# A change to a kernel

A Trainium2 kernel in raw Bass. Each change is traced through the code before it is run; then its result is given, and at the end why.

## The inputs

From the reference program:

~~~python
kernel_name = 'mk_recurrent_d1_jaxref_r2_0768df'
_drawn_inputs = setup_inputs
def setup_inputs(seed: int=0):
    np.random.seed(seed)
    _w = jnp.asarray
    def _L0_attn_setup():
        import jax, jax.numpy as jnp
        import numpy as np
        B, T, D, R = (8, 1024, 1024, 4)
        key = jax.random.key(seed)
        ks = jax.random.split(key, 9)
        u = jax.random.normal(ks[0], (B, T, D), dtype=jnp.float32)
        a = 3.0 + 0.2 * jax.random.uniform(ks[1], (D,), dtype=jnp.float32)
        b = 0.02 * jax.random.normal(ks[2], (D,), dtype=jnp.float32)
        c = 0.02 * jax.random.normal(ks[3], (D,), dtype=jnp.float32)
        d = 0.02 * jax.random.normal(ks[4], (D,), dtype=jnp.float32)
        gate_w = jax.random.normal(ks[5], (D, D), dtype=jnp.float32) / np.float32(np.sqrt(D))
        gate_b = jnp.zeros((D,), dtype=jnp.float32)
        d_lr_u = 0.02 * jax.random.normal(ks[6], (D, R), dtype=jnp.float32)
        d_lr_v = 0.02 * jax.random.normal(ks[7], (R, D), dtype=jnp.float32)
        return {'u': u, 'a': a, 'b': b, 'c': c, 'd': d, 'gate_w': gate_w, 'gate_b': gate_b, 'd_lr_u': d_lr_u, 'd_lr_v': d_lr_v}
    _L0_attn_in = _L0_attn_setup()
    def _L0_ffn_setup():
        import jax, jax.numpy as jnp
        import numpy as np
        TOP_K = 2
        key = jax.random.key(seed)
        ks = jax.random.split(key, 5)
        B, S, D, INTER, E = (4, 1024, 1024, 1024, 8)
        x = jax.random.normal(ks[0], (B, S, D), dtype=jnp.float32)
        w1 = jax.random.normal(ks[1], (INTER, D), dtype=jnp.float32) * (1.0 / np.sqrt(D))
        w3 = jax.random.normal(ks[2], (INTER, INTER), dtype=jnp.float32) * (1.0 / np.sqrt(INTER))
        w2 = jax.random.normal(ks[3], (D, INTER), dtype=jnp.float32) * (1.0 / np.sqrt(INTER))
        wr = jax.random.normal(ks[4], (E, D), dtype=jnp.float32) * (1.0 / np.sqrt(D))
        return {'x': x, 'w1': w1, 'w3': w3, 'w2': w2, 'wr': wr}
    _L0_ffn_in = _L0_ffn_setup()
    _d = {'L0_attn_u': _L0_attn_in['u'], 'L0_attn_a': _L0_attn_in['a'], 'L0_attn_b': _L0_attn_in['b'], 'L0_attn_c': _L0_attn_in['c'], 'L0_attn_d': _L0_attn_in['d'], 'L0_attn_gate_w': _L0_attn_in['gate_w'], 'L0_attn_gate_b': _L0_attn_in['gate_b'], 'L0_attn_d_lr_u': _L0_attn_in['d_lr_u'], 'L0_attn_d_lr_v': _L0_attn_in['d_lr_v'], 'L0_ffn_w1': _L0_ffn_in['w1'], 'L0_ffn_w3': _L0_ffn_in['w3'], 'L0_ffn_w2': _L0_ffn_in['w2'], 'L0_ffn_wr': _L0_ffn_in['wr']}
    _x0 = _d['L0_attn_u']
    _d['L0_attn_u'] = jax.random.normal(jax.random.fold_in(jax.random.key(seed), 1), (4, 1024, 1024), dtype=_x0.dtype)
    del _x0
    return _d
def setup_inputs(seed=0):
    import zlib
    import numpy as np
    out = dict(_drawn_inputs(seed))
    spreads = {'L0_attn_gate_b': (0.0, 0.8)}
    factors = {'L0_attn_a': 8.0,
     'L0_attn_b': 8.0,
     'L0_attn_c': 8.0,
     'L0_attn_gate_w': 4.385,
     'L0_attn_d_lr_u': 8.0,
     'L0_attn_d_lr_v': 8.0,
     'L0_ffn_w1': 7.842,
     'L0_ffn_w3': 2.955,
     'L0_ffn_wr': 8.0}
    for name, (base, spread) in spreads.items():
        noise = np.random.default_rng([zlib.crc32(name.encode()), seed]).standard_normal(out[name].shape)
        drawn = base * np.exp(spread * noise) if base else spread * noise
        out[name] = jnp.asarray(drawn.astype(out[name].dtype))
    for name, factor in factors.items():
        out[name] = (out[name] * factor).astype(out[name].dtype)
    return out
~~~

## The kernel

This version passes the check below. Parts that the changes do not touch are left out, as marked.

~~~python
from contextlib import ExitStack
import concourse.bass as bass
from concourse import mybir
P = 128
D = 1024
KT = D // P
TOK = 4096
SEQ = 1024
UT = 1024
HT = 512
E = 8
RANK = 4
EPS = 1e-5
Q = 32
NQ = P // Q
QC = D // NQ
NU = 4
GATE = 4
L2 = 5
NN = L2 + NU
BATCH = (1, 2, 0, 3)
RAW = 2
SOURCE = {L2: 2, L2 + 1: 3, L2 + 2: 0, L2 + 3: 1}
FOLDED = tuple(n for n in SOURCE if SOURCE[n] < RAW)
JOBS = [(u, r) for u in (2, 3, 0, 1) for r in range(KT)] + [("wr", 0)]
JOBS += [("w1", r) for r in range(KT)]
PLACES = 9
BANKS = 5
# ... lines 29 to 31 left out
ALU = mybir.AluOpType
ACT = mybir.ActivationFunctionType
AX = mybir.AxisListType
CA, CB, CC, CD, CG, CU, CV, CW, CN = 0, 8, 16, 24, 32, 40, 72, 104, 360
CHAINS = ((0, 1), (2,), (3, 4), (5, 6))
CHAINS0 = ((0, 1), (3,), (2,), (4,), (5, 6))
OUT_OF = {1: (0, 0), 4: (1, 0), 5: (1, 1), 6: (0, 1)}
AT_OF = {v: k for k, v in OUT_OF.items()}
BLK = {"a": (0, 0), "c": (1, 0), "b": (0, 1), "d": (1, 1)}
LO_PLACE = ("l0", "l1", "f", "b", "c", "a", "d")
X_FROM = ("a", "c", "f", "b", "c", "a", "d")
PLACE = (
# ... lines 44 to 56 left out
         p=(7, 42), h2=(8, 42), h3=(0, 43), h4=(2, 43), h5=(8, 44), h6=(5, 44)),
    dict(a=(0, 45), c=(4, 45), h0=(2, 46), l0=(6, 46), b=(8, 47), d=(1, 47), h1=(5, 48), l1=(3, 48), f=(7, ("p", 6)),
         p=(2, 49), h2=(6, 49), h3=(5, 50), h4=(3, 50), h5=(6, 51), h6=(7, 51)),
    dict(a=(5, 52), c=(8, 52), h0=(3, 53), l0=(4, 53), b=(6, 54), d=(0, 54), h1=(7, 55), l1=(1, 55), f=(2, ("p", 7)),
         p=(3, 56), h2=(4, 56), h3=(7, 57), h4=(1, 57), h5=(4, 58), h6=(2, 58)),
)
TAIL, TAIL_AFTER = 7, 59
KEPT = [(n, i) for n in range(L2, NN - 1) for i in (1, 4, 5, 6)]
HOME = (("w", 2, 0, 58), ("w", 2, 1, 58), ("w", 3, 0, 59), ("w", 3, 1, 59), ("x", 6, 0, 59),
        ("w", 4, 0, 60), ("w", 4, 1, 60), ("x", 8, 0, 60), ("x", 1, 0, 60),
        ("w", 5, 0, 61), ("w", 5, 1, 61), ("x", 4, 0, 61))
class Waits:
    def __init__(self, eng):
        self.eng = eng
        self.seen = {}
    def wait_ge(self, sem, value):
        if value > self.seen.get(id(sem), 0):
            self.seen[id(sem)] = value
            self.eng.wait_ge(sem, value)
def counts(*names):
    return {name: k + 1 for k, name in enumerate(names)}
def lo_place(n, i):
    if 1 < n < GATE and i in (2, 5):
        return x_from(n, i)
    return f"l{i}" if n == 0 and i in (2, 3) else LO_PLACE[i]
def x_from(n, i):
    if 1 < n < GATE and i in (2, 5):
        return {2: "a", 5: "f"}[i]
    return "f" if (n, i) == (0, 3) else X_FROM[i]
def chains(n):
    return CHAINS if n else CHAINS0
def order(n):
    return [i for c in chains(n) for i in c]
def rank(n, i):
    return 7 * n + order(n).index(i)
def layer_of(n):
    return 0 if n < GATE else 1 if n == GATE else 2
TILES = [(n, p, j) for n in range(NN) for p in range(7) for j in range(4)]
def tile_of(t):
    n, p, j = TILES[t]
    return n, order(n)[p], j
HI = counts(*((0, i) for i in (2, 4, 5, 6)), *((n, i) for n in range(1, NN) for i in range(7)))
LO = HI
TS = counts(*((0, k) for k in (2, 4, 1)), *((n, k) for n in range(1, NN) for k in (1, 2, 4, 3)))
SS = counts(*((0, k) for k in (1, 2, 4)), *((w, k) for w in (1, 2) for k in (1, 3, 2, 4)))
WH = counts(*((0, p) for p in (4, 2, 5, 6)), *((1, p) for p in range(5)), (2, 0), (1, 5), (2, 1), (1, 6),
            *((2, p) for p in range(2, 7)))
WO = counts(*((0, p) for p in (2, 4, 5, 6)), *((w, p) for w in (1, 2) for p in range(7)))
LN = counts(*((n, b) for n in range(RAW, GATE) for b in "acbd"))
LQ = counts(*((n, b) for n in range(GATE) for b in "acbd"))
FOLD = counts(*((n, b) for n in FOLDED for b in "acbd"))
PH = counts(*((NN - 1, i) for i in (4, 5, 1, 6)))
GX = counts(*((i, j) for i in OUT_OF for j in range(4)))
MV = counts(*(2 * u + h for u in (2, 3, 0, 1) for h in range(2)))
BACK = (counts(*range(RAW, GATE)), counts(*range(RAW, GATE), *((n, h) for n in FOLDED for h in range(2))))
PIECES = {"a": 4, "c": 2}
PART = counts(*((b, k) for b in "ac" for k in range(PIECES[b])))
HALVES = (slice(0, 2), slice(2, 4))
def program(nc, x, xT, xa, wB, w11, w1, wr, w2T, small, out):
# ... lines 116 to 123 left out
    bank, before_in_bank = {}, {}
# ... lines 125 to 133 left out
    xh_d = nc.dram_tensor("xh_d", (2, 2, P, 4, HT), F32).ap()
    H_d = nc.dram_tensor("H_d", (NU, 2, 2, P, 4, HT), F32).ap()
    G_d = nc.dram_tensor("G_d", (NU - 1, 2, 2, P, 4, HT), F32).ap()
    sw_d = nc.dram_tensor("sw_d", (E, 1), F32).ap()
    mv_d = nc.dram_tensor("mv_d", (2 * NU, 2, HT), F32).ap()
    pr_d = nc.dram_tensor("pr_d", (P, RANK), F32).ap()
    with ExitStack() as ctx:
        def sb(name, shape, dt=F32):
            return ctx.enter_context(nc.sbuf_tensor(name, shape, dt))
        def ps(name, shape):
            return ctx.enter_context(nc.psum_tensor(name, shape, F32))
        def sem(name):
            return ctx.enter_context(nc.semaphore(name))
        def both(name):
            with nc.sbuf_tensor(name + "f", [P, 4, HT], F32) as f:
                pass
            return f, sb(name + "r", [P, 4, HT], F32R)
        with nc.sbuf_tensor("w2f", [P, KT, D], F32) as w2f:
            pass
        W = [(both(f"wh{p}"), both(f"wl{p}")) for p in range(7)]
        X = []
        for q in range(PLACES):
            if q == TAIL:
                with nc.sbuf_tensor("tail", [P, 4, HT], F32) as tail:
                    pass
            X.append(both(f"x{q}"))
        s1 = sb("s1", [P, 4, HT])
        u3 = sb("u3", [P, 4, HT])
        rows = sb("rows", [P, 2, D])
        bcs = [sb(f"bc{h}", [P, 2, HT]) for h in range(2)]
        cst = sb("cst", [P, CN])
        L = sb("L", [P, TOK // P, E])
# ... lines 166 to 183 left out
        mvs = sb("mvs", [P, Q])
        def w_f(p, part):
            return W[p][part][0][:, :, :]
        def w_r(p, part):
            return W[p][part][1][:, :, :]
        def w_from(w, p):
            return {0: w_f(2, 1), 1: w_f(6, 1), 2: w_f(6, 0)}.get(p, w_f(p, 1)) if w == 0 else w_f(p, 1)
        def piece(buf, c0, m, n):
            return buf[:, c0:c0 + m * n].rearrange("p (m n) -> p m n", n=n)
        Pz = bcs[0][:, :, :].rearrange("p a n -> p (a n)").rearrange("p (t q) -> p t q", q=Q)
# ... lines 194 to 205 left out
        tb = tail[:, :, :].rearrange("p a n -> p (a n)")
        o32 = [tb[:, c:c + 4 * Q] for c in (0, 4 * Q)]
        y8, x8, fin = tb[:, 512:768], tb[:, 768:1024], tb[:, 1024:1280]
        gate8 = u3[:, 0, 0:QC]
        yt = lg[:, 0:KT * Q].rearrange("p (k e) -> p k e", e=Q)
        main = [ps(f"main{i}", [P, HT]) for i in range(BANKS)]
        lgp = [ps(f"lgp{i}", [P, HT]) for i in range(2)]
        spare = ps("spare", [P, HT])
        acc = [lgp[1], spare]
        s_row = [sem(f"s_row{i}") for i in range(2)]
        s_pl = [sem(f"s_pl{i}") for i in range(PLACES)]
        s_wl = [sem(f"s_wl{i}") for i in range(7)]
        s_cst = sem("s_cst")
        s_po = sem("s_po")
        s_pz = sem("s_pz")
# ... lines 221 to 247 left out
        s_mm = sem("s_mm")
        s_pa = sem("s_pa")
        s_p3 = sem("s_p3")
        s_pv = sem("s_pv")
# ... lines 252 to 257 left out
        s_ph = sem("s_ph")
# ... lines 259 to 274 left out
        s_y = sem("s_y")
        s_yt = sem("s_yt")
        s_ye = sem("s_ye")
        s_w2 = sem("s_w2")
        s_x8 = sem("s_x8")
        s_oz = sem("s_oz")
        s_gl = [sem(f"s_gl{k}") for k in range(len(KEPT))]
        s_ft = sem("s_ft")
        s_fm = sem("s_fm")
        s_fe = sem("s_fe")
        s_fin = sem("s_fin")
        s_cp = sem("s_cp")
        s_out = sem("s_out")
        rows8 = [slice(Q * q, Q * q + E) for q in range(NQ)]
        def job_buf(q):
            return rows[:, q % 2, :]
        def job_loaded(on, q):
            on.wait_ge(s_row[q % 2], 16 * (q // 2 + 1))
        def job_done(on, q):
            on.wait_ge(s_st2, q + 1)
        def part(v, b, k):
            m = 4 // PIECES[b]
            return v[:, k * m:(k + 1) * m, :]
        def xf(n, name):
            return X[PLACE[n][name][0]][0][:, :, :]
        def xr(n, name):
            return X[PLACE[n][name][0]][1][:, :, :]
        def in_group(v, q):
            return v.rearrange("p (j q i) -> p q j i", q=NQ, i=Q)[:, q, :, :]
        def done(g):
            return 4 * (g + 1)
        def vacated(on, n, name):
# ... lines 307 to 319 left out
            else:
                on.wait_ge(s_mm, done(was))
        def raw_in(on, n, b):
            if n == 0 and b in "ac":
                for s in s_x0[b]:
                    on.wait_ge(s, 16)
            elif RAW <= n < GATE:
                on.wait_ge(s_ln, LN[(n, b)])
            elif n in FOLDED:
                on.wait_ge(s_fs, FOLD[(n, b)])
            else:
                loaded_in(on, n, b)
        def loaded_in(on, n, b):
            q, v = loads[(n, b)]
            on.wait_ge(s_pl[q], v)
        def x_in(on, n, i):
            on.wait_ge(s_lo, LO[(n, i)])
        def w_in(on, w, i):
            if w == 0 and i < 2:
                b = "ac"[i]
                on.wait_ge(s_wo0, PART[(b, PIECES[b] - 1)])
            elif w == 0 and i == 3:
                on.wait_ge(s_wz, 2)
            else:
                on.wait_ge(s_wo, WO[(w, i)])
        def part_in(on, b, k):
            on.wait_ge(s_xo0, PART[(b, k)])
            on.wait_ge(s_wo0, PART[(b, k)])
        def mm(n, i, j):
            return 4 * rank(n, i) + j + 1
        def pv(n, i, j):
            return 20 * n + 4 * (i - 2) + j + 1
        def pa(n, i, j):
            return 8 * n + 4 * i + j + 1
        def sl(n, i, j):
            return 12 * (n - RAW) + 4 * (i - 4) + j + 1
        def c_buf(n, i, j):
            if i == 1 and n >= L2:
                return xf(n, "p")[:, j, :]
            if i in (1, 5):
                return u3[:, j, :]
            if i == 6:
                return s1[:, j, :]
            return xf(n, "o")[:, j, :] if n < L2 else xt[:, j, :]
        def c_ready(on, n, i, j):
            if i == 1:
                on.wait_ge(s_pa, pa(n, i, j))
            elif n < RAW:
                on.wait_ge(s_pv, pv(n, i, j))
            else:
                on.wait_ge(s_sl, sl(n, i, j))
        def c_gone(on, n, i, j):
            if n == GATE:
                on.wait_ge(s_gx, GX[(i, j)])
                return
            if n == NN - 1:
                on.wait_ge(s_ph, PH[(n, i)])
                return
            st = n if n < GATE else n - 1
            if i in (1, 5):
                on.wait_ge(s_su[j], 32 * st + (16 if i == 1 else 32))
            elif i == 6:
                on.wait_ge(s_ss[j], 16 * st + 16)
            else:
                on.wait_ge(s_sg[j], 16 * st + 16)
        def kept(k):
            kind, q, part_, _ = HOME[k]
            return w_f(q, part_) if kind == "w" else X[q][0][:, :, :]
        def bank_free(on, n, i, j):
            was = before_in_bank[(n, i, j)]
            if was is None:
                return
            if was[1] < 2:
                on.wait_ge(s_pa, pa(*was))
            elif was[:2] == (0, 3):
                on.wait_ge(s_p3, was[2] + 1)
            else:
                on.wait_ge(s_pv, pv(*was))
        job_at = {at: q for q, at in enumerate(
            [(0, *at) for at in ((3, 3), (4, 1), (4, 3), (5, 0), (5, 2), (6, 0), (6, 1), (6, 3))]
# ... lines 400 to 404 left out
                     (3, 5, 1): 3}
        back_at = {(0, 6, 1): (2, 0), (1, 1, 2): (2, 1), (2, 2, 0): (3, 0), (2, 5, 2): (3, 1)}
        save_at = {(1, 4, 3): "a", (1, 5, 2): "c", (2, 0, 1): "b", (2, 1, 0): "d"}
        ending = [bank[(NN - 1, 6, j)] for j in range(4)]
        FB = [b for b in range(BANKS) if b not in ending][0]
        made8 = [main[FB][:, 0:P], lgp[0][:, 0:P]]
        fb_user = {}
        for t, b in bank.items():
            fb_user[b] = t
        block = ctx.enter_context(nc.Block())
        @block.sync
        def _(eng):
            on = Waits(eng)
            def row(q):
                if q >= 2:
                    job_done(on, q - 2)
                of, r = JOBS[q]
                if of == "wr":
                    src = wr
                elif of == "w1":
                    src = w1[r * P:(r + 1) * P, :]
                else:
                    r0 = BATCH[of] * SEQ + r * P
                    src = x[r0:r0 + P, :]
                eng.dma_start(job_buf(q)[0:E, :] if of == "wr" else job_buf(q), src).then_inc(s_row[q % 2], 16)
            def sums_out():
                job_done(on, JOBS.index(("wr", 0)))
                eng.dma_start(sw_d, wrs[0:E, :]).then_inc(s_sws, 16)
            def sums_back():
                on.wait_ge(s_sws, 16)
                eng.dma_start(sw[:, :], sw_d.rearrange("e o -> (o e)").partition_broadcast(P)).then_inc(s_swl, 16)
            def first_block(b, k):
                src = xa[k] if b == "a" else part(xT[BATCH[0], 1, 0], b, k)
                eng.dma_start(part(xf(0, b), b, k), src).then_inc(s_x0[b][k], 16)
            def first_weights(b, k):
                eng.dma_start(part(w_from(0, 1), b, k), part(wB[0, 0, 1], b, k)).then_inc(s_w0[b][k], 16)
            def weights(w, p, o, k):
                if w:
                    on.wait_ge(s_mm, done(7 * ((GATE, L2)[w - 1] - 1) + p))
                eng.dma_start(w_f(p, 1), wB[w, o - 1, k - 1]).then_inc(s_wl[p], 16)
            def load(n, b):
                kh, h = BLK[b]
# ... lines 447 to 449 left out
                elif n == GATE:
                    on.wait_ge(s_xs["acbd".index(b)], 16)
                    src = xh_d[kh, h]
                else:
# ... lines 454 to 458 left out
            def save(b):
                raw_in(on, RAW, b)
                kh, h = BLK[b]
                eng.dma_start(xh_d[kh, h], xf(RAW, b)).then_inc(s_xs["acbd".index(b)], 16)
            def stats_out(s):
                on.wait_ge(s_mvs, MV[s])
                to = mv_d[s].rearrange("r (t q i) -> q (r t) i", q=NQ, i=Q)
                for q in range(NQ):
                    eng.dma_start(to[q], mvs[Q * q:Q * q + 8, :]).then_inc(s_mvd, 16)
            def stats_back(n, h):
                s = 2 * n + h if n < GATE else 2 * SOURCE[n] + h
                on.wait_ge(s_mvd, 16 * NQ * MV[s])
                if RAW < n < GATE:
                    on.wait_ge(s_ln, LN[(n - 1, "cd"[h])])
# ... lines 473 to 480 left out
            def gated(i, j):
                k = GX[(i, j)] - 1
                if k < 4:
                    job_done(on, len(JOBS) - 1)
                else:
                    on.wait_ge(s_gx, k - 3)
                o, h = OUT_OF[i]
                eng.dma_start(xt[:, k % 4, :], xh_d[o, h, :, j, :]).then_inc(s_xt[k % 4], 16)
            def keep_back(k):
                n, i = KEPT[k]
                o, h = OUT_OF[i]
                on.wait_ge(s_mm, done(HOME[k][3]))
                for j in range(4):
                    c_gone(on, n, i, j)
                eng.dma_start(kept(k), G_d[n - L2, o, h]).then_inc(s_gl[k], 16)
            def parts_out():
                on.wait_ge(s_um, 1)
                eng.dma_start(pr_d, prs[:, :]).then_inc(s_ps, 16)
            def parts_back():
                on.wait_ge(s_ps, 16)
                eng.dma_start(bcs[1][:, 1, :], pr_d.rearrange("p r -> (p r)").partition_broadcast(P)).then_inc(s_at, 16)
            def copy(s):
                r0, r1 = max(E, s * P), (s + 1) * P
                eng.dma_start(out[r0:r1, :], x[r0:r1, :]).then_inc(s_cp, 16)
# ... lines 505 to 516 left out
            for t in range(4, len(TILES)):
# ... lines 518 to 579 left out
                if n == L2 and at == (3, 0):
                    parts_out()
                if n == L2 and at == (3, 3):
                    parts_back()
                if n == NN - 1:
                    if at == (4, 0):
                        for k in range(5):
                            keep_back(k)
                        on.wait_ge(s_oz, 1)
                        for q in range(NQ):
                            eng.dma_start(x8[rows8[q], :], x[0:E, q * QC:(q + 1) * QC]).then_inc(s_x8, 16)
                    if at == (2, 0):
                        on.wait_ge(s_mm, done(7 * (NN - 1) + 1))
                        for r in range(2):
                            eng.dma_start(w2f[:, 4 * r:4 * r + 4, :],
                                          w2T.rearrange("(k p) n -> p k n", p=P)[:, 4 * r:4 * r + 4, :]).then_inc(s_w2, 16)
                    if at == (4, 1):
                        on.wait_ge(s_oz, 1)
                        on.wait_ge(s_yt, 1)
                        for q in range(NQ):
                            for g in range(NQ):
                                eng.dma_start(y8[rows8[q], :].rearrange("e (k c) -> e k c", c=P)[:, :, Q * g:Q * (g + 1)],
                                              yt[rows8[g], 2 * q:2 * q + 2, :]).then_inc(s_ye, 16)
                        for k in range(5, len(KEPT)):
                            keep_back(k)
            on.wait_ge(s_fin, 2)
            for q in range(NQ - 1):
                eng.dma_start(out[0:E, q * QC:(q + 1) * QC], fin[rows8[q], :]).then_inc(s_out, 16)
            on.wait_ge(s_cp, 16 * (TOK // P))
            on.wait_ge(s_out, 16 * NQ)
        @block.gpsimd
        def _(eng):
            on = Waits(eng)
            eng.memset(mhalf[:, :], -0.5).then_inc(s_po, 1)
            eng.iota(iota[:, :], pattern=[[-1, E]], base=E, channel_multiplier=0,
                     allow_small_or_imprecise_dtypes=True).then_inc(s_po, 1)
            eng.memset(mvu[:, :, 8:Q], 0.0).then_inc(s_po, 1)
            count = [3]
            def link(ins):
                count[0] += 1
                ins.then_inc(s_po, 1)
                on.wait_ge(s_po, count[0])
            def deviations(s):
                job_done(on, 4 * MV[s] - 1)
                eng.tensor_scalar(mvu[:, s, 0:4], acs[:, s, 0, :], 1.0 / D, None, ALU.mult)
                link(eng.tensor_scalar(mvu[:, s, 4:8], acs[:, s, 1, :], 1.0 / D, EPS, ALU.mult, ALU.add))
                eng.tensor_tensor(mvu[:, s, 4:8], mvu[:, s, 4:8], mhalf[:, :], ALU.pow).then_inc(s_mv, 1)
            for s in MV:
                deviations(s)
            on.wait_ge(s_ln, LN[(GATE - 1, "d")])
            eng.memset(Pz, 0.0).then_inc(s_pz, 1)
            eng.memset(y[:, :, E:Q], 0.0).then_inc(s_y, 1)
            on.wait_ge(s_mm, done(TAIL_AFTER))
            eng.memset(tb[:, 0:D + QC], 0.0).then_inc(s_oz, 1)
        @block.scalar
        def _(eng):
            on = Waits(eng)
            count = [0]
            def link(ins):
                count[0] += 1
                ins.then_inc(s_ac, 1)
                on.wait_ge(s_ac, count[0])
            on.wait_ge(s_po, 1)
# ... lines 643 to 659 left out
            def first_block(b, k):
                on.wait_ge(s_x0[b][k], 16)
                eng.activation(part(xr(0, "h" + "01"[b == "c"]), b, k), part(xf(0, b), b, k), ACT.Copy).then_inc(s_xh0, 1)
            def first_weights(b, k):
                p = "ac".index(b)
                on.wait_ge(s_w0[b][k], 16)
                if (b, k) == ("a", 0):
                    eng.activation(w_r(0, 0)[:, 0, 2 * P:HT], w_from(0, 0)[:, 0, 2 * P:HT], ACT.Copy).then_inc(s_wh0, 1)
                    return
                eng.activation(part(w_r(p, 0), b, k), part(w_from(0, p), b, k), ACT.Copy).then_inc(s_wh0, 1)
            def high3(e):
                vacated(on, 0, "h3")
                on.wait_ge(s_td, e + 1)
                of = HALVES[e]
                eng.activation(xr(0, "h3")[:, of, :], xf(0, "f")[:, of, :], ACT.Copy).then_inc(s_hq, 1)
            def weights3(e):
                on.wait_ge(s_sd, e + 1)
                of = HALVES[e]
                eng.activation(w_r(3, 0)[:, of, :], w_f(3, 1)[:, of, :], ACT.Copy).then_inc(s_wq, 1)
            def activated(n, b):
                on.wait_ge(s_fd, FOLD[(n, b)])
                eng.activation(xf(n, b), xf(n, b), ACT.Silu, scale=-1.0).then_inc(s_fs, 1)
            def high(n, i):
                vacated(on, n, f"h{i}")
                if i in (0, 1, 6):
                    raw_in(on, n, x_from(n, i))
                else:
                    on.wait_ge(s_t, TS[(n, {2: 2, 3: 3, 4: 4, 5: 1}[i])])
                eng.activation(xr(n, f"h{i}"), xf(n, x_from(n, i)), ACT.Copy).then_inc(s_hi, 1)
            def weights(w, p):
                if p in (0, 1, 4):
                    on.wait_ge(s_wl[p], wloads[(w, p)])
                else:
                    on.wait_ge(s_s, SS[(w, {5: 1, 2: 2, 3: 3, 6: 4}[p])])
                if (w, p) == (0, 6):
                    on.wait_ge(s_wo, WO[(0, 2)])
                eng.activation(w_r(p, 0), w_from(w, p), ACT.Copy).then_inc(s_wh, 1)
            def evict(n, i, j):
                bk = main[bank[(n, i, j)]][:, :]
                if i == 0:
                    on.wait_ge(s_mm, mm(n, i, j))
                    if n:
                        c_gone(on, n - 1, 6, j)
                    eng.activation(s1[:, j, :], bk, ACT.Copy).then_inc(s_pa, 1)
                elif (n, i) == (0, 3):
                    on.wait_ge(s_mm, mm(n, i, j))
                    c_gone(on, 0, 1, j)
                    eng.activation(u3[:, j, :], bk, ACT.Copy).then_inc(s_p3, 1)
                elif i == 1:
                    on.wait_ge(s_mm, mm(n, i, j))
                    if n >= L2:
                        vacated(on, n, "p")
                    elif n:
                        c_gone(on, n - 1, 5, j)
                    if n == GATE:
                        on.wait_ge(s_hb, 1)
                        eng.activation(c_buf(n, i, j), bk, ACT.Tanh, bias=hb[:, j:j + 1], scale=0.5).then_inc(s_pa, 1)
                    elif n < RAW:
                        eng.activation(c_buf(n, i, j), bk, ACT.Copy).then_inc(s_pa, 1)
                    else:
                        eng.activation(c_buf(n, i, j), bk, ACT.Silu).then_inc(s_pa, 1)
                elif i in OUT_OF and n >= RAW:
                    on.wait_ge(s_pv, pv(n, i, j))
                    c, o = c_buf(n, i, j), OUT_OF[i][0]
                    if n == GATE:
                        on.wait_ge(s_hb, 1)
                        eng.activation(c, c, ACT.Tanh, bias=hb[:, 4 * o + j:4 * o + j + 1], scale=0.5).then_inc(s_sl, 1)
                    else:
                        eng.activation(c, c, ACT.Silu).then_inc(s_sl, 1)
            def store(n, i, j):
                if n in (GATE, NN - 1) or i not in OUT_OF:
                    return
                c_ready(on, n, i, j)
                o, h = OUT_OF[i]
                if n > GATE and i == 5:
                    c_gone(on, n, 1, j)
                to = H_d[n, o, h, :, j, :] if n < GATE else G_d[n - L2, o, h, :, j, :]
                eng.dma_start(to, c_buf(n, i, j)).then_inc(s_ss[j] if i == 6 else s_sg[j] if i == 4 else s_su[j], 16)
# ... lines 738 to 840 left out
        def _(eng):
            on = Waits(eng)
            def three(o, sh, sl_, mh, ml, first, last):
                eng.matmul(o, sh, mh, start=first, stop=False, skip_group_check=True)
                eng.matmul(o, sh, ml, start=False, stop=False, skip_group_check=True)
                return eng.matmul(o, sl_, mh, start=False, stop=last, skip_group_check=True)
            def warm(idle, times):
                on.wait_ge(s_one, 1)
                for q in range(times):
                    eng.matmul(idle[:, q % 4 * P:(q % 4 + 1) * P], ones, ones, start=True, stop=True)
            def first_product(k):
# ... lines 852 to 855 left out
                if k == 3:
                    part_in(on, "a", k)
                    for j in range(4):
                        three(out_of[j], wh[:, k, js[j]], wl[:, k, js[j]], xh[:, k, :], xl[:, k, :], False,
                              False).then_inc(s_mm, 1)
                    return
                if k == 0:
# ... lines 863 to 877 left out
            def second_product(k):
                xh, xl = xr(0, "h1"), xr(0, "l1")
                wh, wl = w_r(1, 0), w_r(1, 1)
                part_in(on, "c", k * PIECES["c"] // 4)
                for j in range(4):
                    bank_free(on, 0, 1, j)
                    js = slice(j * P, (j + 1) * P)
                    ins = three(main[bank[(0, 1, j)]][:, :], wh[:, k, js], wl[:, k, js], xh[:, k, :], xl[:, k, :],
                                False, k == 3)
                    if k == 3:
                        ins.then_inc(s_mm, 1)
            def product(n, i, j):
                w = layer_of(n)
# ... lines 891 to 899 left out
                for k in range(4):
# ... lines 901 to 906 left out
                    else:
                        ins = three(o, xh[:, k, js], xl[:, k, js], wh[:, k, :], wl[:, k, :], first, last)
                ins.then_inc(s_mm, 1)
            def logits(n, b):
                kh, h = BLK[b]
                on.wait_ge(s_cst, 16)
                raw_in(on, n, b)
                if n and kh == 0:
                    on.wait_ge(s_rt, 2 * n + h - 1)
                for k in range(4):
                    for q in range(NQ):
                        ins = eng.matmul(lgp[h][Q * q:Q * (q + 1), 0:P].rearrange("p (j i) -> p j i", i=Q),
                                         wr32[:, 4 * kh + k, :], in_group(xf(n, b)[:, k, :], q),
                                         start=(kh == 0 and k == 0), stop=(kh == 1 and k == 3))
                ins.then_inc(s_lq, 1)
            def aggregate(n, i, of):
                o, h = OUT_OF[i]
                on.wait_ge(s_pz, 2)
                on.wait_ge(s_rt, 2 * NU)
                u = SOURCE[n]
                if n < NN - 1:
                    on.wait_ge(s_gl[KEPT.index((n, i))], 16)
                for j in of:
                    if n < NN - 1:
                        c = kept(KEPT.index((n, i)))[:, j, :]
                    else:
                        c_ready(on, n, i, j)
                        c = c_buf(n, i, j)
                    for q in range(NQ):
                        ins = eng.matmul(acc[o][Q * q:Q * (q + 1), 0:P].rearrange("p (k i) -> p k i", i=Q),
                                         Pz[:, 8 * u + 4 * h + j, :], in_group(c, q),
                                         start=(n == L2 and h == 0 and j == 0), stop=(n == NN - 1 and h == 1 and j == 3))
                return ins
            def last_product(o, e):
                on.wait_ge(s_w2, 32)
                on.wait_ge(s_ft, 2 - o)
                on.wait_ge(s_pv, pv(*fb_user[FB]))
                on.wait_ge(s_yt, 1)
                for k in range(4 * o, 4 * o + 4):
                    for q in range(NQ):
                        r = q * QC + P * e
                        ins = eng.matmul(made8[e][Q * q:Q * (q + 1), :], tb[:, Q * k:Q * (k + 1)], w2f[:, k, r:r + P],
                                         start=(k == 4), stop=(k == 3))
                return ins
# ... lines 951 to 961 left out
                    if at == (1, 3):
                        for b in "acbd":
                            logits(0, b)
                if n in (1, 2, 3) and at == (0, 3):
                    for b in "acbd":
                        logits(n, b)
            for n, i in KEPT:
                aggregate(n, i, range(4))
            for i in (4, 5, 1, 6):
                aggregate(NN - 1, i, range(4)).then_inc(s_ph, 1)
            for e in range(2):
                last_product(1, e)
            for e in range(2):
                last_product(0, e).then_inc(s_fm, 1)
        @block.vector
        def _(eng):
            on = Waits(eng)
            count = [0]
            def link(ins):
                count[0] += 1
                ins.then_inc(s_dv, 1)
                on.wait_ge(s_dv, count[0])
            def tt(o, a, b, op):
                return eng.tensor_tensor(o, a, b, op)
            def stats_turned(s):
                on.wait_ge(s_mv, MV[s])
                on.wait_ge(s_po, 3)
                if MV[s] > 1:
                    on.wait_ge(s_mvd, 16 * NQ * (MV[s] - 1))
                eng.transpose(mvs[:, :], mvu[:, s, :]).then_inc(s_mvs, 1)
            def first_block(b, k):
                if (b, k) == ("a", 0):
                    on.wait_ge(s_xd, 1)
                else:
                    on.wait_ge(s_xh0, PART[(b, k)] - 1)
                h = "01"[b == "c"]
                tt(part(xr(0, "l" + h), b, k), part(xf(0, b), b, k), part(xr(0, "h" + h), b, k).bitcast(F32),
                   ALU.subtract).then_inc(s_xo0, 1)
            def first_weights(b, k):
                on.wait_ge(s_wh0, PART[(b, k)])
                if (b, k) == ("a", 0):
                    on.wait_ge(s_wc, 2)
                p = "ac".index(b)
                tt(part(w_r(p, 1), b, k), part(w_from(0, p), b, k), part(w_r(p, 0), b, k).bitcast(F32),
                   ALU.subtract).then_inc(s_wo0, 1)
            def difference(e):
                for b in "bd":
                    raw_in(on, 0, b)
                of = HALVES[e]
                tt(xf(0, "f")[:, of, :], xf(0, "d")[:, of, :], xf(0, "b")[:, of, :], ALU.subtract).then_inc(s_td, 1)
            def low3(e):
                on.wait_ge(s_hq, e + 1)
                vacated(on, 0, "l3")
                of = HALVES[e]
                tt(xr(0, "l3")[:, of, :], xf(0, "f")[:, of, :], xr(0, "h3")[:, of, :].bitcast(F32),
                   ALU.subtract).then_inc(s_lz, 1)
            def weights_difference(e):
                for s in s_w0["a"]:
                    on.wait_ge(s, 16)
                on.wait_ge(s_wl[5], wloads[(0, 5)])
                of = HALVES[e]
                tt(w_f(3, 1)[:, of, :], w_f(2, 1)[:, of, :], w_f(5, 1)[:, of, :], ALU.subtract).then_inc(s_sd, 1)
            def low_weights3(e):
                on.wait_ge(s_wq, e + 1)
                of = HALVES[e]
                tt(w_r(3, 1)[:, of, :], w_f(3, 1)[:, of, :], w_r(3, 0)[:, of, :].bitcast(F32), ALU.subtract).then_inc(s_wz, 1)
            def normalize(n, b):
                h = BLK[b][1]
                loaded_in(on, n, b)
                on.wait_ge(s_bc[h], 16 * BACK[h][n])
                mean, rstd = (bcs[h][:, r, :].unsqueeze(1).to_broadcast([P, 4, HT]) for r in range(2))
                link(tt(xf(n, b), xf(n, b), mean, ALU.subtract))
                tt(xf(n, b), xf(n, b), rstd, ALU.mult).then_inc(s_ln, 1)
            def fold(n, b):
                kh, h = BLK[b]
                v = xf(n, b)
                loaded_in(on, n, b)
                on.wait_ge(s_bc[1], 16 * BACK[1][(n, h)])
                job_done(on, len(JOBS) - 1)
                mean, rstd = bcs[1][:, 0, :], bcs[1][:, 1, :].unsqueeze(1).to_broadcast([P, 4, HT])
                for j in range(4):
                    o = 4 * kh + j
                    ins = eng.scalar_tensor_tensor(v[:, j, :], mean, ws[:, o:o + 1], v[:, j, :], ALU.mult, ALU.subtract)
                link(ins)
                tt(v, v, rstd, ALU.mult).then_inc(s_fd, 1)
# ... lines 1047 to 1063 left out
            def x_sum(n, k):
# ... lines 1065 to 1067 left out
                if (n, k) == (0, 2):
                    raw_in(on, 0, "a")
                    on.wait_ge(s_hq, 2)
                    on.wait_ge(s_lz, 2)
                    tt(f, f, a, ALU.add).then_inc(s_t, 1)
                elif k == 1:
                    raw_in(on, n, "a")
# ... lines 1075 to 1120 left out
                def lo_of(p):
                    return w_f(p, 1)
# ... lines 1123 to 1148 left out
            def low_weights(w, p):
                on.wait_ge(s_wh, WH[(w, p)])
                if p == 2:
                    on.wait_ge(s_s, SS[(w, 4 if w else 2)])
                elif p == 5:
                    on.wait_ge(s_s, SS[(w, 2)])
                elif p == 4:
                    on.wait_ge(s_s, SS[(w, 1)])
                tt(w_r(p, 1), w_from(w, p), w_r(p, 0).bitcast(F32), ALU.subtract).then_inc(s_wo, 1)
            def evict(n, i, j):
                if i < 2 or (n, i) == (0, 3):
                    return
                bk = main[bank[(n, i, j)]][:, :]
                on.wait_ge(s_mm, mm(n, i, j))
                old = s1[:, j, :]
                dst = old
                if i == 2:
                    on.wait_ge(s_pa, pa(n, 0, j))
                elif i == 3:
                    on.wait_ge(s_pv, pv(n, 2, j))
                    if n < L2:
                        c_gone(on, n, 1, j)
                    else:
                        c_gone(on, n - 1, 5, j)
                    dst = u3[:, j, :]
                elif i == 4:
                    if n < L2:
                        vacated(on, n, "o")
                    elif n == L2:
                        on.wait_ge(s_gx, 16)
                    else:
                        c_gone(on, n - 1, 4, j)
                    dst = c_buf(n, 4, j)
                    if n == 0:
                        on.wait_ge(s_pv, pv(0, 3, j))
                        old = u3[:, j, :]
                elif i == 5:
                    old = u3[:, j, :]
                    dst = old
                    on.wait_ge(s_pv, pv(n, 3, j))
                tt(dst, old, bk, ALU.add).then_inc(s_pv, 1)
            def upper(j):
                on.wait_ge(s_p3, j + 1)
                on.wait_ge(s_pv, pv(0, 2, j))
                tt(u3[:, j, :], u3[:, j, :], s1[:, j, :], ALU.add).then_inc(s_pv, 1)
            def gated(i, j):
                k = GX[(i, j)] - 1
# ... lines 1196 to 1203 left out
                if h == 0 and j == 3:
                    link(ins)
                    ins = eng.tensor_scalar(ug8[:, 4 * o:4 * o + 4, :], first8, 0.5, None, ALU.mult)
                ins.then_inc(s_gx, 1)
            def logits_turned(c):
                on.wait_ge(s_lq, 2 * (c + 1))
                on.wait_ge(s_rt, c)
                flat = lg[:, 0:P]
                link(eng.transpose(flat, lgp[c % 2][:, 0:P]))
                eng.tensor_copy(L[:, 4 * c:4 * c + 4, :], flat.rearrange("p (j e) -> p j e", e=Q)[:, :, 0:E]).then_inc(s_rt, 1)
            def logits_normalized():
                on.wait_ge(s_rt, 2 * NU)
                on.wait_ge(s_swl, 16)
                on.wait_ge(s_mv, len(MV))
                for s in range(2 * RAW):
                    of = L[:, 4 * s:4 * s + 4, :]
                    mean, rstd = (mvu[:, s, 4 * e:4 * e + 4].unsqueeze(2).to_broadcast([P, 4, E]) for e in range(2))
                    part_ = piece(lg[:, 0:P], 32 * s, 4, E)
                    link(tt(part_, mean, sw[:, :].unsqueeze(1).to_broadcast([P, 4, E]), ALU.mult))
                    link(tt(of, of, part_, ALU.subtract))
                    link(tt(of, of, rstd, ALU.mult))
            def each(v):
                return v.unsqueeze(2).to_broadcast([P, TOK // P, E])
# ... lines 1227 to 1241 left out
            def shares():
                on.wait_ge(s_th, 1)
                on.wait_ge(s_pz, 1)
                eng.tensor_scalar(g12[:, 0, :], th, 0.5, 0.5, ALU.mult, ALU.add)
                link(eng.tensor_scalar(g12[:, 1, :], th, -0.5, 0.5, ALU.mult, ALU.add))
                tt(chosen[0], chosen[0], each(g12[:, 0, :]), ALU.mult)
                link(tt(chosen[1], chosen[1], each(g12[:, 1, :]), ALU.mult))
                tt(Pz[:, :, 0:E], chosen[0], chosen[1], ALU.add).then_inc(s_pz, 1)
            def mean_of_gated():
                on.wait_ge(s_cst, 16)
                on.wait_ge(s_gx, 16)
                link(tt(um[:, :], us[:, 0, :], us[:, 1, :], ALU.add))
                link(eng.tensor_scalar(um[:, :], um[:, :], 0.5 / SEQ, None, ALU.mult))
                du = cst[:, CU:CU + KT * RANK].rearrange("p (k r) -> p k r", r=RANK)
                link(tt(pr[:, :, :], du, um[:, :].unsqueeze(2).to_broadcast([P, KT, RANK]), ALU.mult))
                eng.tensor_reduce(prs[:, :], pr[:, :, :].rearrange("p k r -> p r k"), AX.X, ALU.add).then_inc(s_um, 1)
            def attention():
                on.wait_ge(s_at, 16)
                link(eng.tensor_reduce(rr[:, :], bcs[1][:, 1, :].rearrange("p (q r) -> p r q", r=RANK), AX.X, ALU.add))
                dv = cst[:, CV:CV + KT * RANK].rearrange("p (k r) -> p k r", r=RANK)
                link(tt(pr[:, :, :], dv, rr[:, :].unsqueeze(1).to_broadcast([P, KT, RANK]), ALU.mult))
                link(eng.tensor_reduce(de[:, :], pr[:, :, :], AX.X, ALU.add))
                link(eng.scalar_tensor_tensor(de[:, :], de[:, :], 1.0 / max(1.0, float(RANK)), cst[:, CD:CD + KT],
                                              ALU.mult, ALU.add))
                on.wait_ge(s_hb, 2)
                link(eng.tensor_copy(Gt[:, :, 0], aa[:, :]))
                for t in range(1, E):
                    link(tt(Gt[:, :, t], Gt[:, :, t - 1], aa[:, :], ALU.mult))
                link(eng.tensor_copy(Gi[:, :, :], Gt[:, :, :]))
                link(eng.tensor_scalar(Gi[:, :, 0], Gt[:, :, 0], 1e-6, None, ALU.max))
                link(eng.reciprocal(Gi[:, :, :], Gi[:, :, :]))
                def col(c0):
                    return cst[:, c0:c0 + KT].unsqueeze(2).to_broadcast([P, KT, E])
                y8s = y[:, :, 0:E]
                link(tt(y8s, ug8[:, :, :], col(CB), ALU.mult))
                link(tt(y8s, y8s, Gi[:, :, :], ALU.mult))
                for t in range(1, E):
                    link(tt(y[:, :, t], y[:, :, t], y[:, :, t - 1], ALU.add))
                link(tt(y8s, y8s, Gt[:, :, :], ALU.mult))
                link(tt(y8s, y8s, col(CC), ALU.mult))
                link(tt(ug8[:, :, :], ug8[:, :, :], de[:, :].unsqueeze(2).to_broadcast([P, KT, E]), ALU.mult))
                link(tt(y8s, y8s, ug8[:, :, :], ALU.add))
                on.wait_ge(s_y, 1)
                eng.transpose(yt[:, :, :].rearrange("p k e -> p (k e)"), y[:, :, :].rearrange("p k e -> p (k e)")).then_inc(s_yt, 1)
            def aggregate_turned(o):
                on.wait_ge(s_ph, PH[(NN - 1, 5 if o else 6)])
                on.wait_ge(s_oz, 1)
                eng.transpose(o32[o], acc[o][:, 0:P]).then_inc(s_ft, 1)
            eng.memset(ones, 1.0).then_inc(s_one, 1)
            on.wait_ge(s_x0["a"][0], 16)
            eng.tensor_copy(part(xr(0, "h0"), "a", 0), part(xf(0, "a"), "a", 0)).then_inc(s_xd, 1)
            on.wait_ge(s_w0["a"][0], 16)
            for q in range(2):
                of = slice(q * P, (q + 1) * P)
# ... lines 1296 to 1436 left out
                if n == L2:
                    if at == (1, 2):
                        mean_of_gated()
                if n == L2 + 1 and at == (1, 1):
                    attention()
            evict(NN - 1, 6, 3)
            aggregate_turned(1)
            aggregate_turned(0)
            on.wait_ge(s_x8, 16 * NQ)
            on.wait_ge(s_ye, 16 * NQ * NQ)
            for e in range(2):
                of = slice(e * P, (e + 1) * P)
                on.wait_ge(s_fe, e + 1)
                link(tt(fin[:, of], gate8[:, of], y8[:, of], ALU.mult))
                tt(fin[:, of], fin[:, of], x8[:, of], ALU.add).then_inc(s_fin, 1)
def kernel(**inputs):
    import numpy as np
# ... lines 1454 to 1457 left out
    def rows(v):
        return np.ascontiguousarray(v.reshape(KT, P, -1).transpose(1, 0, 2).reshape(P, -1))
    def blocks(w):
        return w.reshape(2, HT, 2, 4, P).transpose(0, 2, 4, 3, 1)
# ... lines 1462 to 1475 left out
    args = [nc.dram_tensor(n, a.shape, mybir.dt.from_np(a.dtype), kind="ExternalInput").ap() for n, a in arrays.items()]
    out = nc.dram_tensor("out", (TOK, D), F32, kind="ExternalOutput").ap()
# ... lines 1478 to 1481 left out
~~~

## The check

Each version is built for the chip and then run in the instruction-level simulator with its race detector on. The run must end, and the outputs must be finite and agree with the reference within bounds. A version can fail by a data race, a semaphore race, a deadlock, NaN or inf, wrong values, a read of memory that it has not written, or a refusal by the build. The simulator fills memory that was never written with NaN and refuses most reads of bytes that still belong to an earlier tile. The race detector takes semaphore waits and drains, with what follows from them, as order. Queue order serves between TensorE's matmuls and transposes, except in the row-tile case below; on another engine it does not order a compute instruction's write after an earlier compute instruction's read, whatever the distance. It also counts as data races, when nothing orders them, two engines on one PSUM bank and 32-partition quadrant, reads included; two matmuls from different row tiles of one tiling mode into one bank and quadrant; and two Pool instructions in which different Q7 cores both read or both write the same 16 partitions, the cores being counted from each operand's start partition. A wait on an engine's compute instruction covers its earlier compute instructions. Most reads of SBUF or PSUM bytes last written under another tensor's name are refused, padding included.

## Change 1, to the kernel above

~~~diff
--- before.py
+++ after.py
@@ -60,11 +60,9 @@
     dict(a=(5, 52), c=(8, 52), h0=(3, 53), l0=(4, 53), b=(6, 54), d=(0, 54), h1=(7, 55), l1=(1, 55), f=(2, ("p", 7)),
          p=(3, 56), h2=(4, 56), h3=(7, 57), h4=(1, 57), h5=(4, 58), h6=(2, 58)),
 )
-TAIL, TAIL_AFTER = 7, 59
-KEPT = [(n, i) for n in range(L2, NN - 1) for i in (1, 4, 5, 6)]
-HOME = (("w", 2, 0, 58), ("w", 2, 1, 58), ("w", 3, 0, 59), ("w", 3, 1, 59), ("x", 6, 0, 59),
-        ("w", 4, 0, 60), ("w", 4, 1, 60), ("x", 8, 0, 60), ("x", 1, 0, 60),
-        ("w", 5, 0, 61), ("w", 5, 1, 61), ("x", 4, 0, 61))
+TAIL, TAIL_AFTER = 8, 60
+KEPT = [(n, h) for n in range(L2, NN - 1) for h in range(2)]
+HOME = (("w", 2, 58), ("w", 3, 59), ("x", 6, 59), ("w", 4, 60), ("w", 5, 61), ("x", 4, 61))
 class Waits:
     def __init__(self, eng):
         self.eng = eng
@@ -150,9 +148,18 @@
             return f, sb(name + "r", [P, 4, HT], F32R)
         with nc.sbuf_tensor("w2f", [P, KT, D], F32) as w2f:
             pass
-        W = [(both(f"wh{p}"), both(f"wl{p}")) for p in range(7)]
+        pairs = {}
+        def pair_at(kind, q):
+            if (kind, q) in [home[:2] for home in HOME]:
+                with nc.sbuf_tensor(f"pair{kind}{q}", [P, 2, 4, HT], F32) as pairs[(kind, q)]:
+                    pass
+        W = []
+        for p in range(7):
+            pair_at("w", p)
+            W.append((both(f"wh{p}"), both(f"wl{p}")))
         X = []
         for q in range(PLACES):
+            pair_at("x", q)
             if q == TAIL:
                 with nc.sbuf_tensor("tail", [P, 4, HT], F32) as tail:
                     pass
@@ -211,7 +218,7 @@
         main = [ps(f"main{i}", [P, HT]) for i in range(BANKS)]
         lgp = [ps(f"lgp{i}", [P, HT]) for i in range(2)]
         spare = ps("spare", [P, HT])
-        acc = [lgp[1], spare]
+        acc = [spare[:, o * P:(o + 1) * P] for o in range(2)]
         s_row = [sem(f"s_row{i}") for i in range(2)]
         s_pl = [sem(f"s_pl{i}") for i in range(PLACES)]
         s_wl = [sem(f"s_wl{i}") for i in range(7)]
@@ -383,8 +390,7 @@
             else:
                 on.wait_ge(s_sg[j], 16 * st + 16)
         def kept(k):
-            kind, q, part_, _ = HOME[k]
-            return w_f(q, part_) if kind == "w" else X[q][0][:, :, :]
+            return pairs[HOME[k][:2]][:, :, :, :]
         def bank_free(on, n, i, j):
             was = before_in_bank[(n, i, j)]
             if was is None:
@@ -487,12 +493,12 @@
                 o, h = OUT_OF[i]
                 eng.dma_start(xt[:, k % 4, :], xh_d[o, h, :, j, :]).then_inc(s_xt[k % 4], 16)
             def keep_back(k):
-                n, i = KEPT[k]
-                o, h = OUT_OF[i]
-                on.wait_ge(s_mm, done(HOME[k][3]))
-                for j in range(4):
-                    c_gone(on, n, i, j)
-                eng.dma_start(kept(k), G_d[n - L2, o, h]).then_inc(s_gl[k], 16)
+                n, h = KEPT[k]
+                on.wait_ge(s_mm, done(HOME[k][2]))
+                for o in range(2):
+                    for j in range(4):
+                        c_gone(on, n, AT_OF[(o, h)], j)
+                    eng.dma_start(kept(k)[:, o, :, :], G_d[n - L2, o, h]).then_inc(s_gl[k], 16)
             def parts_out():
                 on.wait_ge(s_um, 1)
                 eng.dma_start(pr_d, prs[:, :]).then_inc(s_ps, 16)
@@ -583,7 +589,7 @@
                     parts_back()
                 if n == NN - 1:
                     if at == (4, 0):
-                        for k in range(5):
+                        for k in range(4):
                             keep_back(k)
                         on.wait_ge(s_oz, 1)
                         for q in range(NQ):
@@ -600,7 +606,7 @@
                             for g in range(NQ):
                                 eng.dma_start(y8[rows8[q], :].rearrange("e (k c) -> e k c", c=P)[:, :, Q * g:Q * (g + 1)],
                                               yt[rows8[g], 2 * q:2 * q + 2, :]).then_inc(s_ye, 16)
-                        for k in range(5, len(KEPT)):
+                        for k in range(4, len(KEPT)):
                             keep_back(k)
             on.wait_ge(s_fin, 2)
             for q in range(NQ - 1):
@@ -919,23 +925,25 @@
                                          wr32[:, 4 * kh + k, :], in_group(xf(n, b)[:, k, :], q),
                                          start=(kh == 0 and k == 0), stop=(kh == 1 and k == 3))
                 ins.then_inc(s_lq, 1)
-            def aggregate(n, i, of):
-                o, h = OUT_OF[i]
+            def aggregate_pair(g):
+                n, h = KEPT[g]
                 on.wait_ge(s_pz, 2)
                 on.wait_ge(s_rt, 2 * NU)
-                u = SOURCE[n]
-                if n < NN - 1:
-                    on.wait_ge(s_gl[KEPT.index((n, i))], 16)
-                for j in of:
-                    if n < NN - 1:
-                        c = kept(KEPT.index((n, i)))[:, j, :]
-                    else:
-                        c_ready(on, n, i, j)
-                        c = c_buf(n, i, j)
+                on.wait_ge(s_gl[g], 32)
+                for j in range(4):
+                    c = kept(g)[:, :, j, :].rearrange("p o (k q i) -> p q o k i", q=NQ, i=Q)
                     for q in range(NQ):
-                        ins = eng.matmul(acc[o][Q * q:Q * (q + 1), 0:P].rearrange("p (k i) -> p k i", i=Q),
-                                         Pz[:, 8 * u + 4 * h + j, :], in_group(c, q),
-                                         start=(n == L2 and h == 0 and j == 0), stop=(n == NN - 1 and h == 1 and j == 3))
+                        eng.matmul(spare[Q * q:Q * (q + 1), 0:2 * P].rearrange("p (o k i) -> p o k i", o=2, i=Q),
+                                   Pz[:, 8 * SOURCE[n] + 4 * h + j, :], c[:, q, :, :, :], start=(g == 0 and j == 0),
+                                   stop=False, skip_group_check=True)
+            def aggregate(n, i):
+                o, h = OUT_OF[i]
+                for j in range(4):
+                    c_ready(on, n, i, j)
+                    for q in range(NQ):
+                        ins = eng.matmul(acc[o][Q * q:Q * (q + 1), :].rearrange("p (k i) -> p k i", i=Q),
+                                         Pz[:, 8 * SOURCE[n] + 4 * h + j, :], in_group(c_buf(n, i, j), q),
+                                         start=False, stop=(i == 6 and j == 3), skip_group_check=True)
                 return ins
             def last_product(o, e):
                 on.wait_ge(s_w2, 32)
@@ -965,10 +973,10 @@
                 if n in (1, 2, 3) and at == (0, 3):
                     for b in "acbd":
                         logits(n, b)
-            for n, i in KEPT:
-                aggregate(n, i, range(4))
+            for g in range(len(KEPT)):
+                aggregate_pair(g)
             for i in (4, 5, 1, 6):
-                aggregate(NN - 1, i, range(4)).then_inc(s_ph, 1)
+                aggregate(NN - 1, i).then_inc(s_ph, 1)
             for e in range(2):
                 last_product(1, e)
             for e in range(2):
@@ -1286,7 +1294,7 @@
             def aggregate_turned(o):
                 on.wait_ge(s_ph, PH[(NN - 1, 5 if o else 6)])
                 on.wait_ge(s_oz, 1)
-                eng.transpose(o32[o], acc[o][:, 0:P]).then_inc(s_ft, 1)
+                eng.transpose(o32[o], acc[o]).then_inc(s_ft, 1)
             eng.memset(ones, 1.0).then_inc(s_one, 1)
             on.wait_ge(s_x0["a"][0], 16)
             eng.tensor_copy(part(xr(0, "h0"), "a", 0), part(xf(0, "a"), "a", 0)).then_inc(s_xd, 1)
~~~

### Trace

1. The hunks in order.
 - `TAIL, TAIL_AFTER` go from 7, 59 to 8, 60. `KEPT` becomes 6 pairs (n, h) and `HOME` 6 pair homes.
 - `pair_at` lays 16 KiB names over W[2..5] and places 4 and 6.
 - `acc` goes from `[lgp[1], spare]` to two 128-column slices of `spare`.
 - `kept(k)` returns the pair tensor.
 - `keep_back` issues two DMAs per pair on one `s_gl[k]`.
 - The sync loop splits the pairs 4 + 2 instead of 5 + 7.
 - `aggregate` is split into `aggregate_pair` (256 columns) and `aggregate` for layer 8 only, with one start per quadrant.
 - The PE tail loops follow the new functions.
 - `aggregate_turned` transposes `acc[o]`.

2. Do the pair names cover only the bytes meant? A pair is 2·4·512·4 = 16384 bytes per partition. `both` keeps 4·512·4 = 8192 bytes, so W[p] (wh, wl) is 16384 and two neighbouring places are 16384. `pair_at("w", 2)` opens and closes just before wh2 is allocated, so it lies on wh2 and wl2. `("x", 6)` lies on places 6 and 7, and `("x", 4)` on 4 and 5. `w2f` is 32 KiB over W[0] and W[1], so it does not meet W[2]. The temporary names end before the lasting ones, so the footprint does not grow.

3. Are the homes free at the ranks given? For n = 8 the order is 0..6, so product i has rank 56 + i.
 - W[2..5] are last used at 58, 59, 60, 61, which `HOME` states.
 - Place 6 holds b, then the low part of i = 3 (`LO_PLACE[3]` is "b"), last used at 59. Place 7 holds h3, also 59. The pair waits for 59.
 - Place 4 holds h5, used at 61. Place 5 holds a, then the low part of i = 5, also 61. The pair waits for 61.
 The vector and scalar users of those tiles come before the PE products through `s_lo`, `s_hi` and the weight counts, so `done(...)` covers them.

4. The tail at place 8: c, then the low part of i = 4, last read by product 60. gpsimd runs `on.wait_ge(s_mm, done(TAIL_AFTER))` with 60 before the memset. Place 7 now belongs to pair ("x", 6), so tail and pair are disjoint. Place 3 ("p"), which the layer-8 aggregate of i = 1 reads, is no home.

5. Can the later `s_oz` block anything? Sync at (4, 0) waits for `done(58)`, `done(59)`, `done(60)`, then `s_oz`. Those depend on PE products up to 4 of layer 8. The layer-8 inputs in `PLACE` are placed after ranks 52 to 54 and the layer-2 weights follow rank 34 to 40, so no load those products need sits behind this wait in the printed lines. Lines 518 to 579 are partly unseen. No cycle shows.

6. `keep_back`: k = 0 is (5, 0), with o = 0 → `AT_OF[(0,0)]` = 1 and o = 1 → 4. For h = 1 they are 6 and 5. Each part waits `c_gone` for its four j before reading G_d. The middle entry k = 3 is (6, 1) and the last, k = 5, is (7, 1) at ("x", 4, 61). Two DMAs raise `s_gl[k]` to 32, and PE waits for 32, the full total. The Trainium skill's DMA page warns that intermediate values prove nothing when two DMAs share a semaphore; 32 is the full total for both, so this is safe.

7. `aggregate_pair` operands: `kept(g)[:, :, j, :]` is [128, 2, 512]. It splits into k = 4, q = 4, i = 32, and `c[:, q]` is [128, 2, 4, 32] = 256 columns with steps 2048, 128, 1. The output is `spare[32q:32q+32, 0:256]`, 1 KiB of a 2 KiB bank. Stationary `Pz[...]` is [128, 32]. Partitions stay in dim 0, and three free dims are within the 4-D pattern. Pz is awaited through `s_pz` 2, the kept bytes through `s_gl`. No refusal follows.

8. Does sharing one bank break accumulation? `start=(g == 0 and j == 0)` occurs once in each quadrant q, over all 256 columns. It clears the bits of that bank and quadrant and sets those columns. All later matmuls have start False, so g = 0 j = 1 through g = 5 j = 3 add. Then `aggregate(8, i)` adds into cols 0:128 or 128:256, whose bits are set. Column tiles in different quadrants of the bank are permitted, and all use the whole row height. The sums are sound. The left-out first PE lines may use `spare` for `warm`, but earlier PE writes precede in queue order.

9. Who reads `spare` while PE still writes it? `PH` counts (8,4) = 1, (8,5) = 2, (8,1) = 3, (8,6) = 4. VectorE runs `aggregate_turned(1)` first, which waits
 `on.wait_ge(s_ph, PH[(NN - 1, 5 if o else 6)])`, that is `s_ph` ≥ 2, then `s_oz` ≥ 1, and does `eng.transpose(o32[o], acc[o])`, reading `spare[:, 128:256]` on all four quadrants. PE after its second increment goes on to `aggregate(8, 1)` and `aggregate(8, 6)`, writing `spare[:, 0:128]` in all four quadrants. Columns differ, but bank and quadrants are the same. Before the change `acc[0]` was `lgp[1]`, a different bank, so the early transpose was harmless.

10. Does some other wait order the two? For i = 1 PE waits only on `s_pa`, raised by ScalarE. For i = 6 it waits `s_sl` for (8, 6, j), which follows `evict(NN - 1, 6, 3)` on VectorE; that comes before the transpose, not after it. PE first waits on `s_ft` in `last_product`, after all aggregates. In the other direction the transpose needs only `s_ph` ≥ 2, while those matmuls lead to 3 and 4. `s_oz` comes from gpsimd after product 60. So neither side orders the other. The Trainium skill's PSUM page states that a TensorE write and a VectorE read on one bank and quadrant collide even at disjoint columns; the check counts it as a data race.

11. Remaining: `aggregate_turned(0)` waits `s_ph` ≥ 4, after all `spare` writes, and is clean. `made8` uses `main[FB]` and `lgp[0]`, neither of which is `spare`.

12. Ranking: the layout, home ranks, DMA counts and accumulation flags all close. The fault is the unordered pair in steps 9 and 10: the transpose of `spare[:, 128:256]` after `s_ph` 2 against the matmuls of i = 1 and 6 into `spare[:, 0:128]`. No wait orders it on any schedule, so the race detector is expected to report a PSUM bank conflict near the end of the run.

Verdict before the run: it fails with a data race (chance of passing: 4 in 100).

### Result

The version failed with a data race.

~~~text
PsumBankConflict: PSUM bank conflict (core 0): DVE READ(spare) and the earlier PE WRITE(spare) both use PSUM bank 7, partitions 0-31, and nothing orders them: the earlier instruction is PE instruction #3429 and engine DVE is only synchronized with PE instructions through #3416.
Prior Instruction I-5391 :  PE Matmult out=[dt.float32@spare_set:[[512, 32], [1, 128]]] in=[dt.float32@x3f_set+1536:[[2048, 128], [128, 4], [1, 32]], dt.float32@bc0_set+352:[[1024, 128], [1, 32]]] start_tensor_calc=False stop_tensor_calc=False tile_size=(128, 32) tile_position=(0, 0) 
Current Instruction I-6718 : DVE StreamTranspose wait:S[s_oz]>=1 out=[dt.float32@tail_set+128:[[2048, 128], [1, 128]]] in=[dt.float32@spare_set+128:[[512, 128], [1, 128]]]  update:S[s_ft]++1
~~~

## Trying a fix

Steps 9 and 10 found this. The DVE transpose reads `spare+128`; PE #3429 is the i = 1, j = 3, q = 0 matmul on `x3f_set+1536`. Its group begins at #3417, so #3416 is the end of i = 5, `s_ph` 2. Both transposes need count 4.

~~~diff
--- before.py
+++ after.py
@@ -1293,5 +1293,5 @@
                 eng.transpose(yt[:, :, :].rearrange("p k e -> p (k e)"), y[:, :, :].rearrange("p k e -> p (k e)")).then_inc(s_yt, 1)
             def aggregate_turned(o):
-                on.wait_ge(s_ph, PH[(NN - 1, 5 if o else 6)])
+                on.wait_ge(s_ph, PH[(NN - 1, 6)])
                 on.wait_ge(s_oz, 1)
                 eng.transpose(o32[o], acc[o]).then_inc(s_ft, 1)
~~~

Count 4 comes from the last matmul into `spare`, so both transposes follow every write to that bank. No deadlock appears: the layer-8 aggregates need only evictions and loads issued without `s_ft`, and `last_product` still sees `o32[1]` made first. The remaining risk is a second fault in the pair homes or in left-out lines, but the layout and counts closed in the trace. Chance of passing: 92 in 100.

The patched version passed the check.

The run confirms the cure: with both transposes behind `s_ph` 4, no PE write to `spare` is left unordered. It also bears out the forecast that no deadlock or hidden second fault shows; the patched version was not run on a chip. The whole change stays. Given up is the overlap in which the transpose of `acc[1]` could run beside the aggregates of i = 1 and 6. No other printed place needs the same mend.

## Why change 1 failed

The rule comes from the check's text and the Trainium skill's PSUM page: VectorE reading and TensorE writing one bank and quadrant, with nothing to order them, conflict even at disjoint columns. Before the change `acc = [lgp[1], spare]` kept the two accumulators in different banks, so the wait on i = 5 sufficed.

A chip would be harmed too when the two accesses overlap: that page measured `PSUM_COLLISION` and wrong reads for this pairing. This kernel on a chip: not run.

The trace in hindsight. The forecast before the failing run was right, and for the real cause. Steps 9 and 10 decided it.

Step 5 is false in "the layer-2 weights follow rank 34 to 40": `done(7 * ((GATE, L2)[w - 1] - 1) + p)` with w = 2 gives 28 + p, so 28 to 34. Its conclusion does not depend on that, but it also rested on left-out sync lines. The patched version keeps the tail, the pair homes and the `keep_back` split and passed, which settles that doubt for this check.

Step 10 is inexact in one clause: `s_sl` for (8, 6, j) follows `evict(NN - 1, 6, j)`, which is `evict(NN - 1, 6, 3)` only for j = 3. All four evictions come before the transpose on VectorE, so its conclusion stands.

To carry over. When accumulators share a PSUM bank and a 32-partition quadrant, check that every read or write of one of them by another engine is ordered against PE's writes to the other; disjoint columns do not separate them.
